# A change to a kernel

A Trainium2 kernel in raw Bass. Each change is traced through the code before it is run; then its result is given, and at the end why.

## The inputs

From the reference program:

~~~python
kernel_name = 'mk_adj_resnorm_d1_adj_r2_fb550d'
_drawn_inputs = setup_inputs
def setup_inputs(seed: int=0):
    np.random.seed(seed)
    _w = jnp.asarray
    def _rec_inputs():
        import jax
        import jax.numpy as jnp
        _gk = jax.random.key(seed)
        x = 7.22e-05 + 1 * jax.random.normal(jax.random.fold_in(_gk, 1), (2048, 512), jnp.float32)
        _w = (1.0 + jnp.arange(2048, dtype=jnp.float32)) ** (-0.5)
        _w = _w / _w.mean()
        _pij = jnp.clip(0.000976562 * _w[:, None] * _w[None, :], 0.0, 1.0)
        _a = jax.random.uniform(jax.random.fold_in(_gk, 2), (2048, 2048)) < _pij
        _a = jnp.logical_or(_a, jnp.swapaxes(_a, -1, -2))
        _a = jnp.logical_or(_a, jnp.eye(2048, dtype=bool))
        _af = _a.astype(jnp.float32)
        _d = jnp.maximum(_af.sum(-1), 1.0) ** (-0.5)
        _af = _af * _d[..., :, None] * _d[..., None, :]
        adj = _af
        return (x, adj)
    x, adj = _rec_inputs()
    def _L0_gnn_setup():
        import jax, jax.numpy as jnp
        import numpy as np
        N = 4096
        D = 512
        def adjacent_mat(adj):
            adj = adj + jnp.eye(adj.shape[0], dtype=adj.dtype)
            deg = jnp.sum(adj, axis=1)
            dinv = jnp.where(deg > 0, deg ** (-0.5), 0.0).astype(adj.dtype)
            return dinv[:, None] * adj * dinv[None, :]
        key = jax.random.key(seed)
        k1, k2 = jax.random.split(key)
        x = jax.random.normal(k1, (N, D), dtype=jnp.float32)
        Coefficient2 = 1e-08 * jnp.ones((N, N), dtype=jnp.float32)
        A = jax.random.uniform(k2, (N, N), dtype=jnp.float32)
        return {'x': x, 'Coefficient2': Coefficient2, 'A': A}
    _L0_gnn_all = _L0_gnn_setup()
    _L0_gnn_in = {k: v for k, v in _L0_gnn_all.items() if k in ()}
    del _L0_gnn_all
    return {'x': x, 'adj': adj}
def setup_inputs(seed=0):
    import zlib
    import numpy as np
    out = dict(_drawn_inputs(seed))
    spreads = {}
    factors = {}
    for name, (base, spread) in spreads.items():
        noise = np.random.default_rng([zlib.crc32(name.encode()), seed]).standard_normal(out[name].shape)
        drawn = base * np.exp(spread * noise) if base else spread * noise
        out[name] = jnp.asarray(drawn.astype(out[name].dtype))
    for name, factor in factors.items():
        out[name] = (out[name] * factor).astype(out[name].dtype)
    return out
~~~

## The kernel

This version passes the check below. Lines that stand in the diff are not repeated here, as marked.

~~~python
def build(nc, x, adj, out):
    from contextlib import ExitStack
    import concourse.bass as bass
    from concourse import mybir
    F32, F32R, BF16 = mybir.dt.float32, mybir.dt.float32r, mybir.dt.bfloat16
    ALU = mybir.AluOpType
    ACT = mybir.ActivationFunctionType
    AX = mybir.AxisListType
    P = 128
    N, D = x.shape
    NB = N // P
    G = 4
    NR = NB - G
    CB = 4
# ... lines 15 to 20 stand in the diff
    a_rows = adj.rearrange("(b p) n -> b p n", p=P)
    a_cols = adj.rearrange("(k p) (m c) -> m p k c", p=P, c=P)
    x_rows = x.rearrange("(b p) d -> b p d", p=P)
    out_rows = out.rearrange("(b p) d -> b p d", p=P)
    at_scratch = nc.dram_tensor("at_scratch", [NR, P, NB, P], F32).ap()
    ctx = ExitStack()
    with ctx:
        place = [16640]
        def at(name, shape, dt, offset):
            return nc.alloc_sbuf_tensor_at(name, shape, dt, offset=offset)
        def sb(name, shape, dt):
            size = F
            for n in shape[1:]:
                size *= n
            offset = place[0]
            place[0] += -(-size // 32) * 32
            return at(name, shape, dt, offset), offset
        def sem(name):
            return ctx.enter_context(nc.semaphore(name))
        u_hi, _ = sb("u_hi", [P, NB, D], F32R)
        u_lo, u_lo_at = sb("u_lo", [P, NB, D], F32R)
        x_in = at("x_in", [P, NB, D], F32, u_lo_at)
        z_hi, z_hi_at = sb("z_hi", [P, NB, D], F32R)
        z_lo, z_lo_at = sb("z_lo", [P, NB, D], F32R)
        w0_hi = at("w0_hi", [P, LOTS, G, P], F32R, z_hi_at)
        w0_lo = at("w0_lo", [P, LOTS, G, P], F32R, z_lo_at)
# ... lines 47 to 53 stand in the diff
        col_acc, col_acc_at = sb("col_acc", [P, NB, P], F32)
        x_res = at("x_res", [P, 2, D], F32, col_acc_at)
        y_out = at("y_out", [P, 2, D], F32, col_acc_at + 2 * D * F)
        ident, _ = sb("ident", [P, P], F32)
# ... lines 58 to 64 stand in the diff
        deg_pow, _ = sb("deg_pow", [P, NB], F32)
        dinv, _ = sb("dinv", [P, NB], F32)
        dinv_half, _ = sb("dinv_half", [P, NB], F32)
        stats, _ = sb("stats", [P, 2, 6], F32)
        mean_var, _ = sb("mean_var", [P, 2, 2], F32)
        var_eps, _ = sb("var_eps", [P, 2], F32)
# ... lines 71 to 83 stand in the diff
        s_hi0 = sem("g0_hi_ready")
# ... lines 85 to 92 stand in the diff
        s_pow = sem("deg_pow_made")
        s_dinv = sem("dinv_made")
        s_dhalf = sem("dinv_half_made")
        s_uh = sem("u_hi_ready")
        s_ul = sem("u_lo_ready")
        s_prod = sem("g0_step_done")
        s_row = [sem(f"row_loaded{s}") for s in range(2)]
        s_col = [sem(f"col_loaded{s}") for s in range(2)]
        s_stored = [sem(f"at_stored{s}") for s in range(2)]
        s_row2 = [sem(f"row_loaded_again{s}") for s in range(2)]
        s_at = [sem(f"at_reloaded{s}") for s in range(2)]
        s_xres = [sem(f"xres_loaded{s}") for s in range(2)]
        s_out = [sem(f"out_stored{s}") for s in range(2)]
        s_tr = sem("transposed")
        s_evac = sem("at_copied")
        s_diag = sem("diag_added")
        s_w = sem("w_summed")
        s_hi = sem("hi_ready")
        s_lo = sem("lo_ready")
        s_mm = sem("panel_done")
        s_zh = sem("z_hi_ready")
        s_zl = sem("z_lo_ready")
        s_res = sem("residual_added")
        s_stat = sem("stats_made")
        s_var = sem("var_made")
        s_veps = sem("var_eps_made")
        s_rstd = sem("rstd_made")
        s_y = sem("y_normalised")
        block = ctx.enter_context(nc.Block())
        def piece(t, k, b0, b1):
            slot, shift = k % DEPTH, 0
            if k >= NB - DEPTH:
                slot, shift = 2 + k % 2, k - DEPTH * ((k - NB + DEPTH) // 2)
            of = ((rows, cols), (rows_x, cols_x))[slot // 2][t]
            return of[:, slot % 2, b0 - shift:b1 - shift, :]
        def chunks_of(k):
            return [(b, min(b + CB, NB)) for b in range(k, NB, CB)]
        def mirrored(k):
            return NR <= k < NB - 1
        def chunk_at(k):
# ... lines 133 to 177 stand in the diff
                row_slot_free(p, NR // 2 - 1, j)
                sp.dma_start(rows[:, j].rearrange("p b c -> p (b c)"), a_rows[NR + j]).then_inc(s_row2[j], 16)
                sp.dma_start(x_res[:, j], x_rows[NR + j]).then_inc(s_xres[j], 16)
            for j in range(2):
                sp.wait_ge(s_lo, NC * (NR - 2 + j) + NC)
                sp.dma_start(cols[:, j], at_scratch[j]).then_inc(s_at[j], 16)
            def load_x(s, q, j):
                sp.wait_ge(s_res, s - 1)
                sp.dma_start(x_res[:, j], x_rows[q]).then_inc(s_xres[j], 16)
            def store(s, q, j):
                sp.wait_ge(s_y, s + 1)
                sp.dma_start(out_rows[q], y_out[:, j]).then_inc(s_out[j], 16)
            for s in range(2, G):
                sp.wait_ge(s_tr, NC * (NR + s - 1))
                sp.dma_start(rows[:, s % 2].rearrange("p b c -> p (b c)"), a_rows[NR + s]).then_inc(s_row2[s % 2], 16)
                load_x(s, NR + s, s % 2)
                store(s - 2, NR + s - 2, s % 2)
            for j in range(2):
                load_x(G + j, j, j)
                store(G - 2 + j, NB - 2 + j, j)
                sp.wait_ge(s_lo, NC * (NR + G + j) + NC)
                sp.dma_start(cols[:, j], at_scratch[2 + j]).then_inc(s_at[j], 16)
            with sp.Fori(1, NR // 2 - 1) as i:
                for j in range(2):
                    q = 2 * i + j
                    load_x(G + q, q, j)
                    store(G + q - 2, q - 2, j)
                    sp.wait_ge(s_lo, NC * (NB + q) + NC)
                    sp.dma_start(cols[:, j], at_scratch[q + 2]).then_inc(s_at[j], 16)
            for j in range(2):
                load_x(NB - 2 + j, NR - 2 + j, j)
                store(NB - 4 + j, NR - 4 + j, j)
            for j in range(2):
                store(NB - 2 + j, NR - 2 + j, j)
            for j in range(2):
                sp.wait_ge(s_out[j], 16 * (NB // 2))
        @block.gpsimd
        def _(pool):
            nc.gpsimd.memset(ones[:], 1.0).then_inc(s_const, 1)
            nc.gpsimd.memset(ident[:], 0.0).then_inc(s_const, 1)
            nc.gpsimd.memset(ident2[:], 0.0).then_inc(s_const, 1)
            nc.gpsimd.memset(mhalf[:], -0.5).then_inc(s_const, 1)
            nc.gpsimd.memset(col_acc[:], 0.0).then_inc(s_const, 1)
            pool.wait_ge(s_const, 5)
            for t, v in ((ident, 1.0), (ident2, 2.0)):
                nc.gpsimd.affine_select(out=t[:], in_=t[:], compare_op=ALU.not_equal, fill=v, base=0,
                                        pattern=[[-1, P]], channel_multiplier=1).then_inc(s_ident, 1)
            def invert_root(k):
                pool.wait_ge(s_safe, k + 1)
                nc.gpsimd.tensor_tensor(deg_pow[:, k:k + 1], deg_safe[:, k:k + 1], mhalf[:],
                                        ALU.pow).then_inc(s_pow, 1)
                pool.wait_ge(s_pow, k + 1)
# ... lines 230 to 244 stand in the diff
            with pool.Fori(0, NB // 2) as i:
                for j in range(2):
                    rstd_of(2 * i + j, j)
        @block.tensor
        def _(pe):
            def passes(out_, hi, lo, mov_hi, mov_lo, first, last):
                nc.tensor.matmul(out_, hi, mov_hi, start=first, stop=False)
                nc.tensor.matmul(out_, hi, mov_lo, start=False, stop=False)
                return nc.tensor.matmul(out_, lo, mov_hi, start=False, stop=last)
            def transposes(bank, src, s):
# ... lines 255 to 317 stand in the diff
                    if k // CB not in seen:
                        seen.add(k // CB)
                        pe.wait_ge(s_lo, NC * g + k // CB + 1)
                    between(n)
                    last = passes(acc[j], w_hi[:, j, k], w_lo[:, j, k], mov_hi[:, k], mov_lo[:, k],
                                  n == 0, n == NB - 1)
                last.then_inc(s_mm, 1)
# ... lines 325 to 337 stand in the diff
                if NC * q + c < 2:
                    pe.wait_ge(s_evac, NC * NR)
                else:
                    pe.wait_ge(s_lo, NC * (NR + q) + c - 1)
                transposes(c % 2, rows[:, q % 2, CB * c:CB * c + CB], s_tr)
            def ahead2(q):
                return lambda k: chunk2(q, AHEAD[k]) if k in AHEAD and q < G else None
            pe.wait_ge(s_zl, G + NR - 2)
            multiply(NR - 1, 1, u_hi, u_lo, ahead2(0))
            def z_last(n):
                if n == NB - 1:
                    pe.wait_ge(s_zl, NB)
                ahead2(1)(n)
            pe.wait_ge(s_zl, NB - 1)
            multiply(NR, 0, z_hi, z_lo, z_last, [k for k in range(NB) if k != NR - 1] + [NR - 1])
            for s in range(1, G):
                if s >= 2:
                    pe.wait_ge(s_res, s - 1)
                multiply(NR + s, s % 2, z_hi, z_lo, ahead2(s + 1))
            with pe.Fori(0, NR // 2) as i:
                for j in range(2):
                    s = G + 2 * i + j
                    pe.wait_ge(s_res, s - 1)
# ... lines 361 to 390 stand in the diff
            def high1(p, j, c):
                act.wait_ge(s_w, NC * p + c + 1)
                nc.scalar.activation(w_hi[:, j, CB * c:CB * c + CB], cols[:, j, CB * c:CB * c + CB],
                                     ACT.Copy).then_inc(s_hi, 1)
            def z_high(m, src):
                nc.scalar.activation(z_hi[:, m], src, ACT.Copy, scale=dinv_half[:, bass.ds(m, 1)]).then_inc(s_zh, 1)
            def panel1(p, j, mm):
                copy_at(p, j, 0)
                copy_at(p, j, 1)
                if mm is not None:
                    act.wait_ge(s_mm, mm)
                high1(p, j, 0)
                copy_at(p, j, 2)
                high1(p, j, 1)
# ... lines 405 to 422 stand in the diff
            def high2(q, c):
                act.wait_ge(s_tr, NC * (NR + q) + c + 1)
                nc.scalar.activation(w_hi[:, q % 2, CB * c:CB * c + CB], tp[c % 2], ACT.Copy).then_inc(s_hi, 1)
            def high3(q, i, j):
                act.wait_ge(s_at[j], 16 * i + 16)
                act.wait_ge(s_mm, NR + q - 1)
                for c in range(NC):
                    nc.scalar.activation(w_hi[:, j, CB * c:CB * c + CB], cols[:, j, CB * c:CB * c + CB],
                                         ACT.Copy).then_inc(s_hi, 1)
            for q in range(G):
                act.wait_ge(s_mm, NR + q - 1)
                for c in range(NC):
                    high2(q, c)
                if q == 0:
                    act.wait_ge(s_mm, NR)
                    z_high(NR - 1, acc[1])
            with act.Fori(0, (NB - G) // 2) as i:
                for j in range(2):
                    high3(G + 2 * i + j, i, j)
        @block.vector
        def _(dve):
            dve.wait_ge(s_ident, 2)
# ... lines 445 to 457 stand in the diff
                                        ALU.max).then_inc(s_safe, 1)
                nc.vector.tensor_scalar(deg_pos[:, k:k + 1], deg[:, k:k + 1], -one, None, ALU.is_gt).then_inc(s_pos, 1)
            def u_low(k):
# ... lines 461 to 498 stand in the diff
                    add(cols[:, j, CB * c:CB * c + CB], rows[:, j, CB * c:CB * c + CB],
                        cols[:, j, CB * c:CB * c + CB], s_w)
                dve.wait_ge(s_col[j], 16 * i + 16)
                add(cols[:, j, p], cols[:, j, p], ident2[:], s_diag)
                dve.wait_ge(s_diag, p + 1)
                sum_chunk(0)
                for c in range(1, NC):
                    sum_chunk(c)
                    low(p, j, c - 1, cols[:, j, CB * (c - 1):CB * c])
                low(p, j, NC - 1, cols[:, j, CB * (NC - 1):NB])
            def z_low(n, m, src):
# ... lines 510 to 524 stand in the diff
                    low(NR + q, q % 2, c, tp[c % 2])
            def low3(q, j):
                for c in range(NC):
                    low(NR + q, j, c, cols[:, j, CB * c:CB * c + CB])
            def finish(q, i, j, again):
                dve.wait_ge(s_xres[j], 16 * i + 16)
                if again:
                    dve.wait_ge(s_out[j], 16 * i)
                dve.wait_ge(s_mm, NR + q + 1)
                add(y_out[:, j], acc[j], x_res[:, j], s_res)
                dve.wait_ge(s_res, q + 1)
                nc.vector.bn_stats(stats[:, j], y_out[:, j]).then_inc(s_stat, 1)
                dve.wait_ge(s_ident, 2)
                dve.wait_ge(s_stat, q + 1)
                nc.vector.bn_aggr(mean_var[:, j], stats[:, j]).then_inc(s_var, 1)
                dve.wait_ge(s_var, q + 1)
                nc.vector.tensor_scalar(var_eps[:, j:j + 1], mean_var[:, j, 1:2], EPS, None, ALU.add).then_inc(s_veps, 1)
                dve.wait_ge(s_rstd, q + 1)
                nc.vector.tensor_scalar(y_out[:, j], y_out[:, j], mean_var[:, j, 0:1], rstd[:, j:j + 1],
                                        ALU.subtract, ALU.mult).then_inc(s_y, 1)
            low2(0)
            z_low(NB - 1, NR - 1, acc[1])
            for q in range(G):
                if q < G - 1:
                    low2(q + 1)
                else:
                    low3(q + 1, 0)
                finish(q, q // 2, q % 2, q >= 2)
            with dve.Fori(0, (NB - G) // 2 - 1) as i:
                for j in range(2):
                    q = G + 2 * i + j
                    low3(q + 1, 1 - j)
                    finish(q, G // 2 + i, j, True)
            low3(NB - 1, 1)
            finish(NB - 2, NB // 2 - 1, 0, True)
            finish(NB - 1, NB // 2 - 1, 1, True)
def kernel(x, adj):
    import numpy as np
    import concourse.bacc as bacc
    from concourse import mybir
    from concourse.bass_utils import run_bass_kernel_spmd
    nc = bacc.Bacc("TRN2", target_bir_lowering=False, num_devices=1)
    arrays = {"x": np.ascontiguousarray(x), "adj": np.ascontiguousarray(adj)}
    aps = [nc.dram_tensor(n, a.shape, mybir.dt.float32, kind="ExternalInput").ap() for n, a in arrays.items()]
    out = nc.dram_tensor("out", arrays["x"].shape, mybir.dt.float32, kind="ExternalOutput").ap()
    build(nc, *aps, out)
    return run_bass_kernel_spmd(nc, [arrays], core_ids=[0]).results[0]["out"]
~~~

## The check

Each version is built for the chip and then run in the instruction-level simulator with its race detector on. The run must end, and the outputs must be finite and agree with the reference within bounds. A version can fail by a data race, a semaphore race, a deadlock, NaN or inf, wrong values, a read of memory that it has not written, or a refusal by the build. The simulator fills memory that was never written with NaN and refuses most reads of bytes that still belong to an earlier tile.

## Change 1, to the kernel above

~~~diff
--- before.py
+++ after.py
@@ -15,6 +15,9 @@
     NC = NB // CB
     DEPTH = 4
     LOTS = 8
+    CLOSE = 6
+    STORE_FIRST_AFTER = 11
+    FIRST_SUM, FIRST_HIGH, FIRST_LOW = {0: (0, 1), 1: (2, 3)}, {0: (0,), 1: (1, 2), 2: (3,)}, {1: (1,), 2: (2, 3)}
     EPS = 1e-5
     TINY = 1e-30
     F = 4
@@ -47,7 +50,8 @@
         rows_x = at("rows_x", [P, DEPTH - 2, NB, P], F32, z_hi_at + LOTS * G * P * F)
         cols_x = at("cols_x", [P, DEPTH - 2, NB, P], F32, z_lo_at + LOTS * G * P * F)
         w_hi, w_hi_at = sb("w_hi", [P, 2, NB, P], F32R)
-        w_lo, _ = sb("w_lo", [P, 2, NB, P], F32R)
+        w_lo, w_lo_at = sb("w_lo", [P, 2, NB, P], F32R)
+        at_first = at("at_first", [P, NB, P], F32, w_lo_at + NB * P * F)
         junk = at("junk", [P, 2, NB, P], BF16, w_hi_at + NB * P * F)
         rows, _ = sb("rows", [P, 2, NB, P], F32)
         cols, _ = sb("cols", [P, 2, NB, P], F32)
@@ -58,7 +62,8 @@
         ident2, _ = sb("ident2", [P, P], F32)
         ones, _ = sb("ones", [P, 1], F32)
         mhalf, _ = sb("mhalf", [P, 1], F32)
-        row_sum, _ = sb("row_sum", [P, NB], F32)
+        row_sum, _ = sb("row_sum", [P, 2, NB], F32)
+        deg_part, _ = sb("deg_part", [P, NB], F32)
         deg, _ = sb("deg", [P, NB], F32)
         deg_pos, _ = sb("deg_pos", [P, NB], F32)
         deg_safe, _ = sb("deg_safe", [P, NB], F32)
@@ -71,13 +76,16 @@
         rstd, _ = sb("rstd", [P, 2], F32)
         ps = ctx.enter_context(nc.psum_tensor("ps", [P, 8, CB * P], F32))
         acc0 = [ps[:, m] for m in range(G)]
-        tp = [ps[:, n].rearrange("p (b c) -> p b c", c=P) for n in (G, G + 1, G + 3)]
+        tp = [ps[:, n].rearrange("p (b c) -> p b c", c=P) for n in (G, G + 1)]
         csum = ps[:, G + 2]
         acc = [ps[:, G + 3], ps[:, G + 2]]
         s_const = sem("constants_made")
         s_ident = sem("ident_made")
         s_rx = [sem(f"row_and_x_loaded{s}") for s in range(4)]
         s_c = [sem(f"col_part_loaded{s}") for s in range(4)]
+        s_r0 = [sem(f"row0_half_loaded{h}") for h in range(2)]
+        s_c0 = [sem(f"col0_half_loaded{h}") for h in range(2)]
+        s_x0 = sem("x0_loaded")
         s_t0 = sem("g0_transposed")
         s_diag0 = sem("g0_diag_added")
         s_add0 = sem("g0_chunk_added")
@@ -85,8 +93,11 @@
         s_lo0 = sem("g0_lo_ready")
         s_hiw = sem("g0_mirror_hi_ready")
         s_rsum = sem("row_summed")
+        s_cnext = sem("col_acc_next_made")
+        s_cmid = sem("col_acc_near_made")
         s_cacc = sem("col_acc_made")
         s_ones = sem("col_sum_in_psum")
+        s_dpart = sem("deg_part_made")
         s_deg = sem("deg_made")
         s_safe = sem("deg_safe_made")
         s_pos = sem("deg_pos_made")
@@ -133,45 +144,73 @@
             return sum(len(chunks_of(j)) + mirrored(j) for j in range(k))
         def chunk_end(k):
             return chunk_at(k) + len(chunks_of(k))
+        def row_x_count(k):
+            return 32 * (k // 4 + (k % 4 > 0))
+        def col_count(k):
+            return 16 * (k // 4 + (k % 4 > 0))
+        def pieces_of(k):
+            cs = chunks_of(k)
+            if len(cs) == 1:
+                return [(k, NB, chunk_end(k))]
+            first = (len(cs) + 1) // 2
+            return [(k, cs[first - 1][1], chunk_at(k) + first), (cs[first][0], NB, chunk_end(k))]
+        def pieces_end(k):
+            return sum(len(pieces_of(j)) for j in range(k + 1))
+        HALF = NB // 2
         @block.sync
         def _(sp):
+            def load_first():
+                for h in range(2):
+                    sp.dma_start(rows[:, 0, HALF * h:HALF * h + HALF].rearrange("p b c -> p (b c)"),
+                                 a_rows[0, :, HALF * h * P:(HALF * h + HALF) * P]).then_inc(s_r0[h], 16)
+                for h in range(2):
+                    b = max(1, HALF * h)
+                    sp.dma_start(piece(1, 0, b, HALF * h + HALF), a_cols[0, :, b:HALF * h + HALF]).then_inc(s_c0[h], 16)
+                sp.dma_start(x_in[:, 0], x_rows[0]).then_inc(s_x0, 16)
             def load_step(k):
                 if k >= DEPTH:
                     sp.wait_ge(s_t0, chunk_end(k - DEPTH))
                 if DEPTH <= k < NB - DEPTH:
-                    sp.wait_ge(s_rsum, k - DEPTH + 1)
+                    sp.wait_ge(s_rsum, pieces_end(k - DEPTH))
                     sp.wait_ge(s_cacc, k - DEPTH + 1)
                     sp.wait_ge(s_lo0, k - DEPTH + 1)
                 sp.dma_start(piece(0, k, k, NB).rearrange("p b c -> p (b c)"),
                              a_rows[k, :, k * P:N]).then_inc(s_rx[k % 4], 16)
+                if k == DEPTH:
+                    sp.wait_ge(s_lo, NC)
                 if k < NB - 1:
                     sp.dma_start(piece(1, k, k + 1, NB), a_cols[k, :, k + 1:NB]).then_inc(s_c[k % 4], 16)
                 sp.dma_start(x_in[:, k], x_rows[k]).then_inc(s_rx[k % 4], 16)
-            for k in range(NB):
+            load_first()
+            for k in range(1, NB):
                 load_step(k)
-            for j in range(2):
+                if k == STORE_FIRST_AFTER:
+                    sp.wait_ge(s_evac, NC)
+                    sp.dma_start(at_scratch[0], at_first[:]).then_inc(s_stored[0], 16)
+            for j in (1, 0):
                 k = NB - 2 * DEPTH + j
                 sp.wait_ge(s_t0, chunk_end(k))
-                sp.wait_ge(s_rsum, k + 1)
+                sp.wait_ge(s_rsum, pieces_end(k))
                 sp.wait_ge(s_cacc, k + 1)
                 sp.wait_ge(s_lo0, k + 1)
-                sp.dma_start(rows[:, j].rearrange("p b c -> p (b c)"), a_rows[j]).then_inc(s_row[j], 16)
-                sp.dma_start(cols[:, j], a_cols[j]).then_inc(s_col[j], 16)
+                sp.dma_start(rows[:, j].rearrange("p b c -> p (b c)"), a_rows[2 - j]).then_inc(s_row[j], 16)
+                sp.dma_start(cols[:, j], a_cols[2 - j]).then_inc(s_col[j], 16)
             def store_at(p, j):
                 sp.wait_ge(s_evac, NC * p + NC)
                 sp.dma_start(at_scratch[p], rows[:, j]).then_inc(s_stored[j], 16)
             def row_slot_free(p, i, j):
                 sp.wait_ge(s_stored[j], 16 * i + 16)
                 sp.wait_ge(s_w, NC * p + NC)
-            with sp.Fori(0, NR // 2 - 1) as i:
+            def turn(p, i, j):
+                store_at(p, j)
+                row_slot_free(p, i, j)
+                sp.dma_start(rows[:, j].rearrange("p b c -> p (b c)"), a_rows[p + 2]).then_inc(s_row[j], 16)
+                sp.wait_ge(s_lo, NC * p + NC)
+                sp.dma_start(cols[:, j], a_cols[p + 2]).then_inc(s_col[j], 16)
+            turn(1, 0, 1)
+            with sp.Fori(1, NR // 2 - 1) as i:
                 for j in range(2):
-                    p = 2 * i + j
-                    store_at(p, j)
-                    row_slot_free(p, i, j)
-                    sp.dma_start(rows[:, j].rearrange("p b c -> p (b c)"),
-                                 a_rows[p + 2]).then_inc(s_row[j], 16)
-                    sp.wait_ge(s_lo, NC * p + NC)
-                    sp.dma_start(cols[:, j], a_cols[p + 2]).then_inc(s_col[j], 16)
+                    turn(2 * i + j, i, j)
             for j in range(2):
                 p = NR - 2 + j
                 store_at(p, j)
@@ -230,15 +269,23 @@
                 pool.wait_ge(s_pos, k + 1)
                 nc.gpsimd.tensor_tensor(dinv[:, k:k + 1], deg_pow[:, k:k + 1], deg_pos[:, k:k + 1],
                                         ALU.mult).then_inc(s_dinv, 1)
-            for k in range(NB + 1):
-                if k >= 1:
-                    invert_root(k - 1)
+            def accumulate(k, b0, b1, chunks, signal):
+                pool.wait_ge(s_add0, chunks)
+                return nc.gpsimd.tensor_tensor(col_acc[:, b0:b1], col_acc[:, b0:b1], piece(0, k, b0, b1),
+                                               ALU.add).then_inc(signal, 1)
+            for k in range(NB):
+                n = chunk_at(k)
+                b = k + 2
                 if k < NB - 1:
-                    pool.wait_ge(s_add0, chunk_end(k))
                     if k >= 1:
                         pool.wait_ge(s_cacc, k)
-                    nc.gpsimd.tensor_tensor(col_acc[:, k + 1:NB], col_acc[:, k + 1:NB], piece(0, k, k + 1, NB),
-                                            ALU.add).then_inc(s_cacc, 1)
+                    accumulate(k, k + 1, b, n + 1, s_cnext)
+                if len(chunks_of(k)) > 2:
+                    b = k + 2 * CB
+                    accumulate(k, k + 2, b, n + 2, s_cmid)
+                invert_root(k)
+                if b < NB:
+                    accumulate(k, b, NB, chunk_end(k), s_cacc)
             def rstd_of(q, j):
                 pool.wait_ge(s_veps, q + 1)
                 nc.gpsimd.tensor_tensor(rstd[:, j:j + 1], var_eps[:, j:j + 1], mhalf[:], ALU.pow).then_inc(s_rstd, 1)
@@ -255,63 +302,86 @@
                 for b in range(src.shape[1]):
                     last = nc.tensor.transpose(tp[bank][:, b], src[:, b], ident[:])
                 last.then_inc(s, 1)
-            def bank_free(n):
-                if n >= 3:
-                    pe.wait_ge(s_add0, n - 2)
-            def transpose_step(k):
-                n = chunk_at(k)
-                pe.wait_ge(s_rx[k % 4], 32 * (k // 4) + 32)
-                if k < NB - 1:
-                    pe.wait_ge(s_c[k % 4], 16 * (k // 4) + 16)
-                for b0, b1 in chunks_of(k):
-                    bank_free(n)
-                    for b in range(b0, b1):
-                        src = piece(0 if b == k else 1, k, b, b + 1)[:, 0]
-                        last = nc.tensor.transpose(tp[n % 3][:, b - b0], src, ident[:])
-                    last.then_inc(s_t0, 1)
-                    n += 1
+            def transpose_chunk(k, n, b0, b1):
+                if n < 2:
+                    pe.wait_ge(s_evac, n + NC - 1)
+                else:
+                    pe.wait_ge(s_add0, n - 1)
+                if k == 0:
+                    pe.wait_ge(s_c0[(b1 - 1) // HALF], 16)
+                elif b0 == k:
+                    pe.wait_ge(s_rx[k % 4], row_x_count(k))
+                    if k < NB - 1:
+                        pe.wait_ge(s_c[k % 4], col_count(k))
+                for b in range(b0, b1):
+                    src = piece(0 if b == k else 1, k, b, b + 1)[:, 0]
+                    last = nc.tensor.transpose(tp[n % 2][:, b - b0], src, ident[:])
+                last.then_inc(s_t0, 1)
             def mirror_step(k):
                 n = chunk_end(k)
                 pe.wait_ge(s_add0, n)
-                transposes(n % 3, piece(0, k, k + 1, NB), s_t0)
+                transposes(n % 2, piece(0, k, k + 1, NB), s_t0)
             def col_sums(k):
-                pe.wait_ge(s_cacc, k)
+                pe.wait_ge(s_cnext, k)
                 pe.wait_ge(s_deg, k)
                 nc.tensor.matmul(csum[:, k:k + 1], col_acc[:, k], ones[:], start=True, stop=True).then_inc(s_ones, 1)
-            def multiply0(k):
-                pe.wait_ge(s_ul, k + 1)
-                pe.wait_ge(s_lo0, k + 1)
-                if k > NR:
-                    pe.wait_ge(s_add0, chunk_end(k - 1) + 1)
-                for m in range(G):
+            def multiply0(k, m):
+                if m == 0:
+                    pe.wait_ge(s_ul, k + 1)
+                    pe.wait_ge(s_lo0, k + 1)
+                    if k > NR:
+                        pe.wait_ge(s_add0, chunk_end(k - 1) + 1)
+                if m < G:
                     last = passes(acc0[m], w0_hi[:, k % LOTS, m], w0_lo[:, k % LOTS, m], u_hi[:, k], u_lo[:, k],
                                   k == 0, k == NB - 1)
-                last.then_inc(s_prod, 1)
+                    if m == G - 1:
+                        last.then_inc(s_prod, 1)
+                else:
+                    pe.wait_ge(s_lo, k // CB + 1)
+                    last = passes(acc[0], w_hi[:, 0, k], w_lo[:, 0, k], u_hi[:, k], u_lo[:, k],
+                                  k == 0, k == NB - 1)
+                    if k == NB - 1:
+                        last.then_inc(s_mm, 1)
             def chunk1(p, i, j, c):
                 if c == 0:
                     pe.wait_ge(s_row[j], 16 * i + 16)
                 n = NC * p + c
-                if isinstance(n, int) and n < 2:
+                if isinstance(n, int) and n < NC + 2:
                     pe.wait_ge(s_add0, chunk_end(NB - 1))
                 else:
                     pe.wait_ge(s_evac, n - 1)
                 transposes(c % 2, rows[:, j, CB * c:CB * c + CB], s_tr)
             pe.wait_ge(s_ident, 2)
-            for k in range(NB + 1):
-                if k >= 2:
-                    col_sums(k - 1)
+            for c in range(NC):
+                pe.wait_ge(s_r0[CB * c // HALF], 16)
+                if c >= 2:
+                    pe.wait_ge(s_evac, c - 1)
+                transposes(c % 2, rows[:, 0, CB * c:CB * c + CB], s_tr)
+            for k in range(NB):
+                if k >= 1:
+                    col_sums(k)
                 if k >= 1 and mirrored(k - 1):
                     mirror_step(k - 1)
-                if k < NB:
-                    transpose_step(k)
+                if k <= CLOSE:
+                    done = k - 1
                 else:
-                    chunk1(0, 0, 0, 0)
-                    chunk1(0, 0, 0, 1)
-                if k >= 2:
-                    multiply0(k - 2)
-            chunk1(0, 0, 0, 2)
-            multiply0(NB - 1)
-            chunk1(0, 0, 0, 3)
+                    done = k - 2 if k > CLOSE + 1 else -1
+                products = list(range(G + 1)) if done >= 0 else []
+                for n, (b0, b1) in enumerate(chunks_of(k)):
+                    if n >= 2 and products:
+                        multiply0(done, products.pop(0))
+                    transpose_chunk(k, chunk_at(k) + n, b0, b1)
+                for m in products:
+                    multiply0(done, m)
+            chunk1(1, 0, 1, 0)
+            chunk1(1, 0, 1, 1)
+            for m in range(G + 1):
+                multiply0(NB - 2, m)
+            chunk1(1, 0, 1, 2)
+            multiply0(NB - 1, 0)
+            chunk1(1, 0, 1, 3)
+            for m in range(1, G + 1):
+                multiply0(NB - 1, m)
             def multiply(g, j, mov_hi, mov_lo, between, order=range(NB)):
                 seen = set()
                 for n, k in enumerate(order):
@@ -325,13 +395,14 @@
             AHEAD = {1: 0, 4: 1, 7: 2, 10: 3}
             def ahead1(p, i, j):
                 return lambda k: chunk1(p, i, j, AHEAD[k]) if k in AHEAD else None
-            multiply(0, 0, u_hi, u_lo, ahead1(1, 0, 1))
-            with pe.Fori(0, NR // 2 - 1) as i:
-                for j in (1, 0):
-                    p = 2 * i + 2 - j
-                    n_i, n_j = (i + 1, 0) if j == 1 else (i + 1, 1)
+            multiply(1, 1, u_hi, u_lo, ahead1(2, 0, 0))
+            with pe.Fori(0, NR // 2 - 2) as i:
+                for j in range(2):
+                    p = 2 * i + 2 + j
                     pe.wait_ge(s_zl, G + p - 1)
-                    multiply(p, j, u_hi, u_lo, ahead1(p + 1, n_i, n_j))
+                    multiply(p, j, u_hi, u_lo, ahead1(p + 1, i + 1, 1 - j))
+            pe.wait_ge(s_zl, G + NR - 3)
+            multiply(NR - 2, 0, u_hi, u_lo, ahead1(NR - 1, NR // 2 - 1, 1))
             def chunk2(q, c):
                 if c == 0:
                     pe.wait_ge(s_row2[q % 2], 16 * (q // 2) + 16)
@@ -361,30 +432,39 @@
                     multiply(NR + s, j, z_hi, z_lo, lambda n: None)
         @block.scalar
         def _(act):
-            for k in range(NB + 1):
+            for c in range(NC):
+                act.wait_ge(s_tr, c + 1)
+                nc.scalar.activation(at_first[:, CB * c:CB * c + CB], tp[c % 2], ACT.Copy).then_inc(s_evac, 1)
+            def high_first(c):
+                act.wait_ge(s_w, c + 1)
+                nc.scalar.activation(w_hi[:, 0, CB * c:CB * c + CB], cols[:, 0, CB * c:CB * c + CB],
+                                     ACT.Copy).then_inc(s_hi, 1)
+            for k in range(NB):
                 if k >= 1 and mirrored(k - 1):
                     j = k - 1
                     act.wait_ge(s_t0, chunk_end(j) + 1)
                     act.wait_ge(s_prod, NB - LOTS)
-                    nc.scalar.activation(w0_hi[:, k % LOTS:LOTS, j - NR], tp[chunk_end(j) % 3][:, 0:NB - k],
+                    nc.scalar.activation(w0_hi[:, k % LOTS:LOTS, j - NR], tp[chunk_end(j) % 2][:, 0:NB - k],
                                          ACT.Copy).then_inc(s_hiw, 1)
-                if k >= 1:
-                    act.wait_ge(s_dinv, k)
-                    nc.scalar.activation(u_hi[:, k - 1], x_in[:, k - 1], ACT.Copy,
-                                         scale=dinv[:, k - 1:k]).then_inc(s_uh, 1)
-                if k < NB:
+                if k >= 2:
+                    act.wait_ge(s_rsum, pieces_end(k - 2))
+                for t, (b0, b1, chunks) in enumerate(pieces_of(k)):
                     if k < NR:
-                        act.wait_ge(s_add0, chunk_end(k))
+                        act.wait_ge(s_add0, chunks)
                     else:
                         act.wait_ge(s_diag0, k - NR + 1)
-                    if k >= LOTS:
-                        act.wait_ge(s_prod, k - LOTS + 1)
-                    b = max(k, NR)
-                    nc.scalar.activation(w0_hi[:, k % LOTS, b - NR:G], piece(0, k, b, NB), ACT.Copy).then_inc(s_hi0, 1)
-                    if k >= 2:
-                        act.wait_ge(s_rsum, k - 1)
-                    nc.scalar.activation(junk[:, k % 2, 0:NB - k], piece(0, k, k, NB), ACT.Copy,
-                                         accum_out=row_sum[:, k:k + 1]).then_inc(s_rsum, 1)
+                    nc.scalar.activation(junk[:, k % 2, b0:b1], piece(0, k, b0, b1), ACT.Copy,
+                                         accum_out=row_sum[:, t, k:k + 1]).then_inc(s_rsum, 1)
+                if k >= LOTS:
+                    act.wait_ge(s_prod, k - LOTS + 1)
+                b = max(k, NR)
+                nc.scalar.activation(w0_hi[:, k % LOTS, b - NR:G], piece(0, k, b, NB), ACT.Copy).then_inc(s_hi0, 1)
+                if k == 0:
+                    act.wait_ge(s_x0, 16)
+                act.wait_ge(s_dinv, k + 1)
+                nc.scalar.activation(u_hi[:, k], x_in[:, k], ACT.Copy, scale=dinv[:, k:k + 1]).then_inc(s_uh, 1)
+                for c in FIRST_HIGH.get(k, ()):
+                    high_first(c)
             def copy_at(p, j, c):
                 act.wait_ge(s_tr, NC * p + c + 1)
                 nc.scalar.activation(rows[:, j, CB * c:CB * c + CB], tp[c % 2], ACT.Copy).then_inc(s_evac, 1)
@@ -405,18 +485,17 @@
                 copy_at(p, j, 3)
                 high1(p, j, 2)
                 high1(p, j, 3)
-            panel1(0, 0, None)
+            panel1(1, 1, None)
             act.wait_ge(s_prod, NB)
             act.wait_ge(s_dhalf, 1)
             for m in range(G):
                 z_high(NR + m, acc0[m])
-            panel1(1, 1, None)
+            act.wait_ge(s_mm, 1)
+            z_high(0, acc[0])
             def step1(p, j):
                 panel1(p + 1, 1 - j, p)
                 act.wait_ge(s_mm, p + 1)
                 z_high(p, acc[j])
-            act.wait_ge(s_mm, 1)
-            z_high(0, acc[0])
             with act.Fori(0, NR // 2 - 1) as i:
                 for j in (1, 0):
                     step1(2 * i + 2 - j, j)
@@ -445,13 +524,20 @@
             def add(out_, a, b, s):
                 return nc.vector.tensor_tensor(out_, a, b, ALU.add).then_inc(s, 1)
             def degrees(k):
-                dve.wait_ge(s_rsum, k + 1)
+                two = len(pieces_of(k)) == 2
+                made, signal = (deg_part, s_dpart) if two else (deg, s_deg)
+                dve.wait_ge(s_rsum, pieces_end(k) - two)
                 if k == 0:
-                    nc.vector.tensor_scalar(deg[:, 0:1], row_sum[:, 0:1], 0.5, None, ALU.mult).then_inc(s_deg, 1)
+                    nc.vector.tensor_scalar(made[:, 0:1], row_sum[:, 0, 0:1], 0.5, None, ALU.mult).then_inc(signal, 1)
                 else:
                     dve.wait_ge(s_ones, k)
-                    nc.vector.tensor_scalar(deg[:, k:k + 1], csum[:, k:k + 1], row_sum[:, k:k + 1], 0.5, ALU.add,
-                                            ALU.mult).then_inc(s_deg, 1)
+                    nc.vector.tensor_scalar(made[:, k:k + 1], csum[:, k:k + 1], row_sum[:, 0, k:k + 1], 0.5, ALU.add,
+                                            ALU.mult).then_inc(signal, 1)
+                if two:
+                    dve.wait_ge(s_rsum, pieces_end(k))
+                    dve.wait_ge(s_dpart, k + 1)
+                    nc.vector.tensor_scalar(deg[:, k:k + 1], row_sum[:, 1, k:k + 1], 0.5, deg_part[:, k:k + 1],
+                                            ALU.mult, ALU.add).then_inc(s_deg, 1)
                 dve.wait_ge(s_deg, k + 1)
                 one = 1.0 if k < NR else 0.0
                 nc.vector.tensor_scalar(deg_safe[:, k:k + 1], deg[:, k:k + 1], one, TINY, ALU.add,
@@ -461,38 +547,53 @@
                 dve.wait_ge(s_uh, k + 1)
                 nc.vector.scalar_tensor_tensor(u_lo[:, k], x_in[:, k], dinv[:, k:k + 1], u_hi[:, k], ALU.mult,
                                                ALU.subtract).then_inc(s_ul, 1)
-            for k in range(NB + 1):
-                if k >= 1:
-                    degrees(k - 1)
-                if k >= 1 and mirrored(k - 1):
-                    dve.wait_ge(s_hiw, k - NR)
-                    nc.vector.tensor_tensor(w0_lo[:, k % LOTS:LOTS, k - 1 - NR], tp[chunk_end(k - 1) % 3][:, 0:NB - k],
-                                            w0_hi[:, k % LOTS:LOTS, k - 1 - NR], ALU.subtract).then_inc(s_add0, 1)
-                if k < NB:
-                    dve.wait_ge(s_rx[k % 4], 32 * (k // 4) + 32)
-                    n = chunk_at(k)
-                    for b0, b1 in chunks_of(k):
-                        dve.wait_ge(s_t0, n + 1)
-                        w = piece(0, k, b0, b1)
-                        add(w, tp[n % 3][:, 0:b1 - b0], w, s_add0)
-                        n += 1
-                    if k >= NR:
-                        diag = piece(0, k, k, k + 1)[:, 0]
-                        dve.wait_ge(s_add0, n)
-                        add(diag, diag, ident2[:], s_diag0)
-                if k >= 1:
-                    u_low(k - 1)
-                if k < NB:
-                    b = max(k, NR)
-                    dve.wait_ge(s_hi0, k + 1)
-                    nc.vector.tensor_tensor(w0_lo[:, k % LOTS, b - NR:G], piece(0, k, b, NB),
-                                            w0_hi[:, k % LOTS, b - NR:G], ALU.subtract).then_inc(s_lo0, 1)
-            dve.wait_ge(s_dinv, NB)
-            nc.vector.tensor_scalar(dinv_half[:], dinv[:], 0.5, None, ALU.mult).then_inc(s_dhalf, 1)
             def low(g, j, c, src):
                 dve.wait_ge(s_hi, NC * g + c + 1)
                 nc.vector.tensor_tensor(w_lo[:, j, CB * c:CB * c + CB], src, w_hi[:, j, CB * c:CB * c + CB],
                                         ALU.subtract).then_inc(s_lo, 1)
+            def sum_first(c):
+                b = CB * c
+                if c == 0:
+                    dve.wait_ge(s_add0, 1)
+                    add(cols[:, 0, 0], rows[:, 0, 0], ident2[:], s_diag)
+                    b = 1
+                dve.wait_ge(s_evac, c + 1)
+                add(cols[:, 0, b:CB * c + CB], at_first[:, b:CB * c + CB], cols[:, 0, b:CB * c + CB], s_w)
+            for k in range(NB):
+                if k >= 1 and mirrored(k - 1):
+                    dve.wait_ge(s_hiw, k - NR)
+                    nc.vector.tensor_tensor(w0_lo[:, k % LOTS:LOTS, k - 1 - NR], tp[chunk_end(k - 1) % 2][:, 0:NB - k],
+                                            w0_hi[:, k % LOTS:LOTS, k - 1 - NR], ALU.subtract).then_inc(s_add0, 1)
+                if k == 1:
+                    dve.wait_ge(s_x0, 16)
+                    u_low(0)
+                    low(0, 0, 0, cols[:, 0, 0:CB])
+                if k >= 1:
+                    dve.wait_ge(s_rx[k % 4], row_x_count(k))
+                n = chunk_at(k)
+                for t, (b0, b1) in enumerate(chunks_of(k)):
+                    dve.wait_ge(s_t0, n + 1)
+                    w = piece(0, k, b0, b1)
+                    add(w, tp[n % 2][:, 0:b1 - b0], w, s_add0)
+                    n += 1
+                    if k >= 2 and t == min(1, len(chunks_of(k)) - 1):
+                        u_low(k - 1)
+                if k >= NR:
+                    diag = piece(0, k, k, k + 1)[:, 0]
+                    dve.wait_ge(s_add0, n)
+                    add(diag, diag, ident2[:], s_diag0)
+                for c in FIRST_SUM.get(k, ()):
+                    sum_first(c)
+                degrees(k)
+                b = max(k, NR)
+                dve.wait_ge(s_hi0, k + 1)
+                nc.vector.tensor_tensor(w0_lo[:, k % LOTS, b - NR:G], piece(0, k, b, NB),
+                                        w0_hi[:, k % LOTS, b - NR:G], ALU.subtract).then_inc(s_lo0, 1)
+                for c in FIRST_LOW.get(k, ()):
+                    low(0, 0, c, cols[:, 0, CB * c:CB * c + CB])
+            u_low(NB - 1)
+            dve.wait_ge(s_dinv, NB)
+            nc.vector.tensor_scalar(dinv_half[:], dinv[:], 0.5, None, ALU.mult).then_inc(s_dhalf, 1)
             def panel1(p, i, j):
                 def sum_chunk(c):
                     dve.wait_ge(s_evac, NC * p + c + 1)
@@ -510,15 +611,15 @@
                 dve.wait_ge(s_zh, n + 1)
                 nc.vector.scalar_tensor_tensor(z_lo[:, m], src, dinv_half[:, bass.ds(m, 1)], z_hi[:, m], ALU.mult,
                                                ALU.subtract).then_inc(s_zl, 1)
-            panel1(0, 0, 0)
+            dve.wait_ge(s_stored[0], 16)
+            panel1(1, 0, 1)
             for m in range(G):
                 z_low(m, NR + m, acc0[m])
-            panel1(1, 0, 1)
             z_low(G, 0, acc[0])
             with dve.Fori(0, NR // 2 - 1) as i:
                 for j in (1, 0):
                     p = 2 * i + 2 - j
-                    panel1(p + 1, i + 1, 1 - j)
+                    panel1(p + 1, i + (1 - j), 1 - j)
                     z_low(G + p, p, acc[j])
             def low2(q):
                 for c in range(NC):
~~~

### Trace

1. Hunks in order.
   - Constants: CLOSE=6, STORE_FIRST_AFTER=11, three schedule dicts.
   - Buffers: `at_first` is laid over `w_lo` slot 1; `row_sum` gains two parts; `deg_part` is new.
   - PSUM: `tp` drops from three banks to two (4, 5), and bank 7 is left to `acc[0]`.
   - Semaphores: s_r0, s_c0, s_x0, s_cnext, s_cmid, s_dpart.
   - Helpers: `row_x_count`, `col_count`, `pieces_of`, `pieces_end`.
   - SP: block row 0 loads in halves, `at_first` is stored after step 11, panels start at 1.
   - Pool: each accumulation splits in up to three.
   - PE: row 0 is transposed first, products interleave, and panel 0 accumulates in phase 0 as m=4.
   - ACT and DVE: panel 0's hi, sum and lo move into steps 0 to 2.

2. Space. Four 32768-byte buffers, four of 16384 and `col_acc` at 8192 make 204800. Identities add 1024 and the small tiles about 800, with `row_sum` now 128 and `deg_part` 64. From 16640 the end is near 223264, below 229376. `at_first` is 16*128*4 = 8192 bytes, exactly slot 1 of `w_lo`. It fits.

3. Does anything overwrite `at_first` while it is live? ACT writes it four times (s_evac 1 to 4). DVE reads it in `sum_first`, and SP stores it after `sp.wait_ge(s_evac, NC)`. The next writer of those bytes is `low(1, 1, ...)` in panel 1, and DVE first executes `dve.wait_ge(s_stored[0], 16)`. Panel 0 uses slot 0 only. Closed.

4. Row 0's raw transposes against the in-place adds. DVE chunk 0 writes `rows[:, 0, 0:4]` after s_t0>=1. PE chunk 0 waits s_evac>=3 and chunk 1 waits s_evac>=4, so the raw reads are over. Bank 4 was last read by evac 3 (c=2), bank 5 by evac 4 (c=3). Loads: c=0,1 wait s_r0[0], c=2,3 s_r0[1]; column chunks (0,4),(4,8) wait s_c0[0] and the rest s_c0[1]. Blocks 1..7 and 8..15 are loaded, and block 0 of the transpose comes from `piece(0, ...)`.

5. Is `cols[:, 0, 0]`, never loaded, read unwritten? `add(cols[:, 0, 0], rows[:, 0, 0], ident2[:], s_diag)` writes it after s_add0>=1. At that point rows holds A00+A00^T, so the result has the form of the other panels. The following add increments s_w to 1, and ACT's `high_first(0)` waits for that. VectorE's queue is strict FIFO according to the Trainium skill's PSUM page, so the diagonal add precedes it. The other columns are overwritten only after DVE has waited s_t0>=4, when PE has read them. s_diag is 1, and panel 1 waits for 2.

6. Two transpose banks in phase 0. Chunk n>=2 waits s_add0>=n-1, so add n-2, the last user of that bank, is finished. Mirrors wait s_add0>=n; their ACT read precedes the DVE subtraction that increments s_add0, and chunk n+2 waits past it. ACT and DVE use the same `chunk_end(j) % 2`. No bank collision.

7. Could phase 0 stall? At k=1 PE runs chunks 0 and 1, then `multiply0(0, 0)`, needing s_ul 1 and s_lo0 1. DVE runs `u_low(0)` at the head of step 1 and lo0 at step 0. m=4 needs s_lo 1 from `low(0, 0, 0, ...)`, which needs s_hi 1 from ACT step 0, which needs s_w 1 from DVE step 0. At k=6 product 5 needs s_ul 6; `u_low(5)` follows chunk t=1, already transposed. At k=7 there is none; k=8 gives 6, k=15 gives 13, then 14 and 15. ACT step 15 needs s_prod 8, from product 7 at k=9. `high_first(1)`, `(2)` need s_w 3 in step 1, where DVE sums chunks 2 and 3 before `degrees(1)`. Lows 2 and 3 in step 2 need s_hi 4, made after dinv 3. No cycle.

8. SP step 4 waits s_lo 4 between row and column loads. DVE reaches it at the end of step 2, with rows 0 to 3 loaded by then. That wait also ends all readers of panel 0's `cols[:, 0]`. The row reload waits s_rsum 2, s_cacc 1 and s_lo0 1, which covers `sum_first(0)`, earlier on DVE. Counts without k=0: k=4 gives 32 on s_rx[0], k=8 gives 64, k=5 gives 64 on s_rx[1]; all match.

9. Pool. k=0 adds [1,2) after one chunk, [2,8) after two, [8,16) after four. k=7 adds [8,9), [9,15), [15,16). k=8 adds [9,10), [10,16). k=13 adds [14,15), [15,16); k=14 only [15,16). s_cacc stops at 14; the largest waits are 14 on Pool and 10 on SP. s_cnext reaches 15, as `col_sums(15)` needs. `col_sums(k)` reads a column whose last addition is step k-1's s_cnext. Each step's first addition waits for the previous step's last.

10. Degrees. Two pieces occur for k=0..11, so `s_dpart` k+1 is contiguous. The result (csum+part0)*0.5 + part1*0.5 equals the old formula. Immediate and [P,1] scalars are legal on VectorE. The unused second `row_sum` entry for k>=12 is never read. Junk reuse waits on `pieces_end(k-2)`, and panel 1's write to `w_hi` slot 1 waits s_w, which follows `degrees(15)`.

11. Bank 7: PE starts `acc[0]` at k=0 and increments s_mm once at m=4, k=15. ACT waits s_mm 1 before `z_high(0, acc[0])`; `multiply(2, 0)` waits s_zl 5, which is `z_low(4, 0)`. Bank 6 passes from csum to panel 1 only after s_lo 5, past the last csum read.

12. Panel counters. Slot 1 holds 1, 3, ..., 11 and slot 0 holds 2, ..., 10. PE: p=2 asks panel 3 for s_row[1] 32; p=3 asks panel 4 for s_row[0] 32; p=9 asks panel 10 for 80; the last asks panel 11 for 96. DVE: panel 2 waits s_col[0] 16, panel 3 s_col[1] 32, panel 11 96. SP stores: p=2 gives s_stored[0] 32, p=10 and 11 give 96. s_evac for chunk1(1) c=2 is 5, after four initial copies and one more. s_tr and s_lo keep panel 0's four. Loops end: SP i=4 loads 10 and 11, PE i=3 ends at p=9. All agree.

13. Forecast: no fault found. The riskiest new access is `at_first` sharing `w_lo` slot 1, closed by `dve.wait_ge(s_stored[0], 16)`; next is the reuse of `cols[:, 0]`, closed by `sp.wait_ge(s_lo, NC)`. The version should pass.

Verdict before the run: it passes the check (chance of passing: 87 in 100).

### Result

The version passed the check.

## Why change 1 passed

A near version failed with a semaphore race:

~~~text
SemaphoreRace: SP (I-104) increments semaphore 102:row_and_x_loaded0 from 16 to 32 and is not ordered after Activation (I-2038)'s wait for it >= 16, which can be met by SP (I-90) (incremented it to 16) and also by this update: on hardware the wait may pass after either.
~~~

From that version to this one:

~~~diff
--- before.py
+++ after.py
@@ -86,4 +86,5 @@
         s_r0 = [sem(f"row0_half_loaded{h}") for h in range(2)]
         s_c0 = [sem(f"col0_half_loaded{h}") for h in range(2)]
+        s_x0 = sem("x0_loaded")
         s_t0 = sem("g0_transposed")
         s_diag0 = sem("g0_diag_added")
@@ -145,7 +146,7 @@
             return chunk_at(k) + len(chunks_of(k))
         def row_x_count(k):
-            return 32 * (k // 4) + (32 if k % 4 else 16)
+            return 32 * (k // 4 + (k % 4 > 0))
         def col_count(k):
-            return 16 * (k // 4) + (16 if k % 4 else 0)
+            return 16 * (k // 4 + (k % 4 > 0))
         def pieces_of(k):
             cs = chunks_of(k)
@@ -166,5 +167,5 @@
                     b = max(1, HALF * h)
                     sp.dma_start(piece(1, 0, b, HALF * h + HALF), a_cols[0, :, b:HALF * h + HALF]).then_inc(s_c0[h], 16)
-                sp.dma_start(x_in[:, 0], x_rows[0]).then_inc(s_rx[0], 16)
+                sp.dma_start(x_in[:, 0], x_rows[0]).then_inc(s_x0, 16)
             def load_step(k):
                 if k >= DEPTH:
@@ -460,5 +461,5 @@
                 nc.scalar.activation(w0_hi[:, k % LOTS, b - NR:G], piece(0, k, b, NB), ACT.Copy).then_inc(s_hi0, 1)
                 if k == 0:
-                    act.wait_ge(s_rx[0], row_x_count(0))
+                    act.wait_ge(s_x0, 16)
                 act.wait_ge(s_dinv, k + 1)
                 nc.scalar.activation(u_hi[:, k], x_in[:, k], ACT.Copy, scale=dinv[:, k:k + 1]).then_inc(s_uh, 1)
@@ -565,5 +566,5 @@
                                             w0_hi[:, k % LOTS:LOTS, k - 1 - NR], ALU.subtract).then_inc(s_add0, 1)
                 if k == 1:
-                    dve.wait_ge(s_rx[0], row_x_count(0))
+                    dve.wait_ge(s_x0, 16)
                     u_low(0)
                     low(0, 0, 0, cols[:, 0, 0:CB])
~~~

The easiest place to break is the arrival of block 0's x. ACT and DVE read `x_in[:, 0]` late in step 0 and at the head of step 1, while SP already runs ahead.

In the near version that load incremented `s_rx[0]` and both engines waited `row_x_count(0)`, which was 16. SP's row load for step 4 increments the same semaphore. It is fenced by `s_t0` at 4, `s_rsum` at 2, `s_cacc` at 1 and `s_lo0` at 1 before it is issued.

DVE's `s_lo0` increment needs nothing of ACT later than `s_hi0`, and ACT raises `s_hi0` just before its x wait; `s_t0`, `s_rsum` and `s_cacc` at these counts need nothing that ACT does after it either. None of these therefore places the load after that wait or after the completion of block 0's x load, and `sp.wait_ge(s_lo, NC)` stands after the row DMA. The message shows this pattern: SP I-104 takes `row_and_x_loaded0` from 16 to 32, unordered after Activation I-2038's wait for 16. I-104 is step 4's row load: in that version block 0's x load takes `s_rx[0]` to 16, and step 4's row load is SP's next increment of it.

The rule is the message's: a wait must not be satisfiable by an increment that is ordered neither after the wait nor after the increments that the wait counted. The Trainium skill's DMA page gives the same hazard for two transfers sharing one semaphore.

Here `.then_inc(s_x0, 16)` is that semaphore's only increment, so `act.wait_ge(s_x0, 16)` and `dve.wait_ge(s_x0, 16)` have one meaning. `s_rx[0]` starts with step 4 and reaches 32, as the new `row_x_count(4)` states.

On a chip. No chip run of this version is shown, and a pass in the simulator leaves that open.

The trace in hindsight. The forecast was right, but the deciding point was only half argued. Step 8 counted `s_rx[0]` correctly (32 at step 4, 64 at step 8) without asking whether a later increment is ordered after each wait or after the increments that the wait counted. Step 1 lists `s_x0`, and no step says why it is separate from `s_rx[0]`. The run settles, for the simulator, the two-bank transposes of step 6, the interleaving of step 7 and the overlay of step 3. No step rested on left-out lines.

To carry over. When a prologue load is split off from a rotating set of DMA semaphores, check for each wait not only the count but whether the next increment of that semaphore is ordered after it or after the increments that it counted; a semaphore with a single increment needs no such order.
